# Earlier second rotary half (Q/K projection, rotation, part splits, stacking), interleaved output projection, and the FFN input remainder shared between GpSimd and VectorE

A Trainium2 kernel in raw Bass, reviewed for correctness before it was run.

## The reference

~~~python
import numpy as np
import jax
import jax.numpy as jnp
def _softmax(x, axis=-1):
    return jax.nn.softmax(x, axis=axis)
def _gelu(x):
    return jax.nn.gelu(x, approximate=True)
def _silu(x):
    return jax.nn.silu(x)
def _sigmoid(x):
    return jax.nn.sigmoid(x)
def _layernorm(x, axis=-1, eps=1e-05):
    m = jnp.mean(x, axis=axis, keepdims=True)
    v = jnp.var(x, axis=axis, keepdims=True)
    return (x - m) / jnp.sqrt(v + eps)
def _scatter_add(tgt, idx, src, axis=0):
    return tgt.at[idx].add(src)
def _segment_sum(src, seg, n):
    return jax.ops.segment_sum(src, seg, n)
kernel_name = 'mk_adaln_d1_jaxref_r4_2e6611'
def setup_inputs(seed: int=0):
    np.random.seed(seed)
    _w = jnp.asarray
    def _L0_attn_setup():
        import jax, jax.numpy as jnp
        import numpy as np
        DIM = 256
        NUM_HEADS = 16
        HD = DIM // NUM_HEADS
        ROPE_DIM = 64
        ROPE_BASE = 10000.0
        def _apply_rope(t):
            D = t.shape[-1]
            N = t.shape[2]
            pos = jnp.arange(N, dtype=t.dtype)
            inv = 1.0 / ROPE_BASE ** (jnp.arange(0, D, 2, dtype=t.dtype) / D)
            freqs = pos[:, None] * inv[None, :]
            cos = jnp.cos(freqs)[None, None]
            sin = jnp.sin(freqs)[None, None]
            e = t[..., 0::2]
            o = t[..., 1::2]
            eo = e * cos - o * sin
            oo = e * sin + o * cos
            return jnp.stack([eo, oo], axis=-1).reshape(t.shape)
        key = jax.random.key(seed)
        ks = jax.random.split(key, 5)
        B, N = (2, 512)
        s = 0.02
        return {'x': jax.random.normal(ks[0], (B, N, DIM), dtype=jnp.float32), 'qkv_w': jax.random.normal(ks[1], (3 * DIM, DIM), dtype=jnp.float32) * s, 'qkv_b': jax.random.normal(ks[2], (3 * DIM,), dtype=jnp.float32) * s, 'proj_w': jax.random.normal(ks[3], (DIM, DIM), dtype=jnp.float32) * s, 'proj_b': jax.random.normal(ks[4], (DIM,), dtype=jnp.float32) * s}
    _L0_attn_in = _L0_attn_setup()
    def _L0_ffn_setup():
        import jax, jax.numpy as jnp
        import numpy as np
        H = 256
        M = 128
        E = 16
        TOP_K = 4
        N_GROUP = 4
        TOPK_GROUP = 2
        SCALE = 2.5
        B, S = (2, 256)
        def _gate(x2d, gate_kernel, gate_bias):
            n = x2d.shape[0]
            logits = jnp.dot(x2d.astype(jnp.float32), gate_kernel.astype(jnp.float32))
            scores = jax.nn.sigmoid(logits)
            scores_for_choice = scores + gate_bias
            group_scores = scores_for_choice.reshape(n, N_GROUP, E // N_GROUP)
            top2 = jax.lax.top_k(group_scores, k=2)[0]
            group_sum = jnp.sum(top2, axis=-1)
            group_idx = jax.lax.top_k(group_sum, k=TOPK_GROUP)[1]
            group_mask = jnp.zeros_like(group_sum).at[jnp.arange(n)[:, None], group_idx].set(1.0)
            score_mask = jnp.repeat(group_mask[:, :, None], E // N_GROUP, axis=2).reshape(n, E)
            masked_scores = jnp.where(score_mask > 0, scores_for_choice, 0.0)
            topk_weight, topk_idx = jax.lax.top_k(masked_scores, k=TOP_K)
            topk_weight = topk_weight / (jnp.sum(topk_weight, axis=-1, keepdims=True) + 1e-20)
            topk_weight = topk_weight * SCALE
            return (topk_idx, topk_weight)
        key = jax.random.key(seed)
        ks = jax.random.split(key, 9)
        sc_h = 1.0 / np.sqrt(H)
        sc_m = 1.0 / np.sqrt(M)
        return {'hidden_states': jax.random.normal(ks[0], (B, S, H), jnp.float32), 'gate_kernel': jax.random.normal(ks[1], (H, E), jnp.float32) * sc_h, 'gate_bias': jax.random.normal(ks[2], (E,), jnp.float32) * 0.01, 'w_gate': jax.random.normal(ks[3], (E, H, M), jnp.float32) * sc_h, 'w_up': jax.random.normal(ks[4], (E, H, M), jnp.float32) * sc_h, 'w_down': jax.random.normal(ks[5], (E, M, H), jnp.float32) * sc_m, 'sw_gate': jax.random.normal(ks[6], (H, 2 * M), jnp.float32) * sc_h, 'sw_up': jax.random.normal(ks[7], (H, 2 * M), jnp.float32) * sc_h, 'sw_down': jax.random.normal(ks[8], (2 * M, H), jnp.float32) * (1.0 / np.sqrt(2 * M))}
    _L0_ffn_in = _L0_ffn_setup()
    _L0_c = _w((lambda *s: np.random.randn(*s).astype(np.float32) * 0.05)(16, 256))
    _L0_wmod = _w((lambda *s: np.random.randn(*s).astype(np.float32) * 0.05)(256, 6 * 256) * 256 ** (-0.5))
    _d = {'L0_attn_x': _L0_attn_in['x'], 'L0_attn_qkv_w': _L0_attn_in['qkv_w'], 'L0_attn_qkv_b': _L0_attn_in['qkv_b'], 'L0_attn_proj_w': _L0_attn_in['proj_w'], 'L0_attn_proj_b': _L0_attn_in['proj_b'], 'L0_ffn_gate_kernel': _L0_ffn_in['gate_kernel'], 'L0_ffn_gate_bias': _L0_ffn_in['gate_bias'], 'L0_ffn_w_gate': _L0_ffn_in['w_gate'], 'L0_ffn_w_up': _L0_ffn_in['w_up'], 'L0_ffn_w_down': _L0_ffn_in['w_down'], 'L0_ffn_sw_gate': _L0_ffn_in['sw_gate'], 'L0_ffn_sw_up': _L0_ffn_in['sw_up'], 'L0_ffn_sw_down': _L0_ffn_in['sw_down'], 'L0_c': _L0_c, 'L0_wmod': _L0_wmod}
    _x0 = _d['L0_attn_x']
    _d['L0_attn_x'] = jax.random.normal(jax.random.fold_in(jax.random.key(seed), 1), (16, 512, 256), dtype=_x0.dtype)
    del _x0
    return _d
def reference(L0_attn_x, L0_attn_qkv_w, L0_attn_qkv_b, L0_attn_proj_w, L0_attn_proj_b, L0_ffn_gate_kernel, L0_ffn_gate_bias, L0_ffn_w_gate, L0_ffn_w_up, L0_ffn_w_down, L0_ffn_sw_gate, L0_ffn_sw_up, L0_ffn_sw_down, L0_c, L0_wmod):
    def _L0_attn_ref(x, qkv_w, qkv_b, proj_w, proj_b):
        import jax, jax.numpy as jnp
        import numpy as np
        DIM = 256
        NUM_HEADS = 16
        HD = DIM // NUM_HEADS
        ROPE_DIM = 64
        ROPE_BASE = 10000.0
        def _apply_rope(t):
            D = t.shape[-1]
            N = t.shape[2]
            pos = jnp.arange(N, dtype=t.dtype)
            inv = 1.0 / ROPE_BASE ** (jnp.arange(0, D, 2, dtype=t.dtype) / D)
            freqs = pos[:, None] * inv[None, :]
            cos = jnp.cos(freqs)[None, None]
            sin = jnp.sin(freqs)[None, None]
            e = t[..., 0::2]
            o = t[..., 1::2]
            eo = e * cos - o * sin
            oo = e * sin + o * cos
            return jnp.stack([eo, oo], axis=-1).reshape(t.shape)
        B, N, C = x.shape
        H, D = (NUM_HEADS, HD)
        scale = D ** (-0.5)
        qkv = x @ qkv_w.T + qkv_b
        qkv = qkv.reshape(B, N, 3, H, D).transpose(2, 0, 3, 1, 4)
        q, k, v = (qkv[0], qkv[1], qkv[2])
        q = jnp.concatenate([_apply_rope(q[..., :ROPE_DIM]), q[..., ROPE_DIM:]], axis=-1)
        k = jnp.concatenate([_apply_rope(k[..., :ROPE_DIM]), k[..., ROPE_DIM:]], axis=-1)
        attn = jnp.einsum('bhnd,bhmd->bhnm', q, k) * scale
        attn = jax.nn.softmax(attn, axis=-1)
        out = jnp.einsum('bhnm,bhmd->bhnd', attn, v)
        out = out.transpose(0, 2, 1, 3).reshape(B, N, C)
        return out @ proj_w.T + proj_b
    def _L0_ffn_ref(hidden_states, gate_kernel, gate_bias, w_gate, w_up, w_down, sw_gate, sw_up, sw_down):
        import jax, jax.numpy as jnp
        import numpy as np
        H = 256
        M = 128
        E = 16
        TOP_K = 4
        N_GROUP = 4
        TOPK_GROUP = 2
        SCALE = 2.5
        B, S = (2, 256)
        def _gate(x2d, gate_kernel, gate_bias):
            n = x2d.shape[0]
            logits = jnp.dot(x2d.astype(jnp.float32), gate_kernel.astype(jnp.float32))
            scores = jax.nn.sigmoid(logits)
            scores_for_choice = scores + gate_bias
            group_scores = scores_for_choice.reshape(n, N_GROUP, E // N_GROUP)
            top2 = jax.lax.top_k(group_scores, k=2)[0]
            group_sum = jnp.sum(top2, axis=-1)
            group_idx = jax.lax.top_k(group_sum, k=TOPK_GROUP)[1]
            group_mask = jnp.zeros_like(group_sum).at[jnp.arange(n)[:, None], group_idx].set(1.0)
            score_mask = jnp.repeat(group_mask[:, :, None], E // N_GROUP, axis=2).reshape(n, E)
            masked_scores = jnp.where(score_mask > 0, scores_for_choice, 0.0)
            topk_weight, topk_idx = jax.lax.top_k(masked_scores, k=TOP_K)
            topk_weight = topk_weight / (jnp.sum(topk_weight, axis=-1, keepdims=True) + 1e-20)
            topk_weight = topk_weight * SCALE
            return (topk_idx, topk_weight)
        orig_shape = hidden_states.shape
        x = hidden_states.reshape(-1, orig_shape[-1])
        topk_idx, topk_weight = _gate(x, gate_kernel, gate_bias)
        onehot = (topk_idx[:, :, None] == jnp.arange(E)[None, None, :]).astype(topk_weight.dtype)
        combine = jnp.einsum('nke,nk->ne', onehot, topk_weight)
        g = jnp.einsum('nh,ehm->enm', x, w_gate)
        u = jnp.einsum('nh,ehm->enm', x, w_up)
        inter = jax.nn.silu(g) * u
        y_e = jnp.einsum('enm,emh->enh', inter, w_down)
        y = jnp.einsum('ne,enh->nh', combine, y_e)
        shared = jnp.dot(jax.nn.silu(jnp.dot(x, sw_gate)) * jnp.dot(x, sw_up), sw_down)
        return (y + shared).reshape(orig_shape)
    x = L0_attn_x
    mod = (_silu(L0_c) @ L0_wmod).reshape(L0_c.shape[0], 6, 1, -1)
    sa, ca, ga, sb, cb, gb = (mod[:, 0], mod[:, 1], mod[:, 2], mod[:, 3], mod[:, 4], mod[:, 5])
    ga = (2 * (ga >= 0) - 1) * jnp.maximum(jnp.abs(ga), 0.25)
    gb = (2 * (gb >= 0) - 1) * jnp.maximum(jnp.abs(gb), 0.25)
    h = _layernorm(x, axis=-1) * (1 + ca) + sa
    x = x + ga * _L0_attn_ref(h, L0_attn_qkv_w, L0_attn_qkv_b, L0_attn_proj_w, L0_attn_proj_b)
    h = _layernorm(x, axis=-1) * (1 + cb) + sb
    x = x + gb * _L0_ffn_ref(h, L0_ffn_gate_kernel, L0_ffn_gate_bias, L0_ffn_w_gate, L0_ffn_w_up, L0_ffn_w_down, L0_ffn_sw_gate, L0_ffn_sw_up, L0_ffn_sw_down)
    return x
_drawn_inputs = setup_inputs
def setup_inputs(seed=0):
    import zlib
    import numpy as np
    out = dict(_drawn_inputs(seed))
    spreads = {}
    factors = {'L0_attn_qkv_w': 8.0,
     'L0_attn_qkv_b': 7.368,
     'L0_attn_proj_w': 6.954,
     'L0_attn_proj_b': 12.203}
    for name, (base, spread) in spreads.items():
        noise = np.random.default_rng([zlib.crc32(name.encode()), seed]).standard_normal(out[name].shape)
        drawn = base * np.exp(spread * noise) if base else spread * noise
        out[name] = jnp.asarray(drawn.astype(out[name].dtype))
    for name, factor in factors.items():
        out[name] = (out[name] * factor).astype(out[name].dtype)
    return out
~~~

## The kernel before

This version passed the check below.

Parts that the change does not touch are left out, as marked.

~~~python
from contextlib import ExitStack
import numpy as np
import concourse.bass as bass
from concourse import mybir
F32 = mybir.dt.float32
F32R = mybir.dt.float32r
BF16 = mybir.dt.bfloat16
ALU = mybir.AluOpType
ACT = mybir.ActivationFunctionType
AX = mybir.AxisListType
P = 128
NB, N, C = 16, 512, 256
H, HD = 16, 16
HALF = HD // 2
E, M = 16, 128
SLOTS = E + 2
TT = N // P
CT = C // P
Q4 = H // 4
LN_EPS = 1e-5
TOPK_EPS = 1e-20
ROUTE_SCALE = 2.5
GATE_MIN = 0.25
SM_SCALE = float(HD) ** -0.5
CONST_DMAS = 11
SENTINEL = -3.0e38
Q_PART = (0, 0, 1, 1, 0, 2)
K_PART = (0, 1, 0, 1, 2, 0)
GROUPS = len(Q_PART)
ROWS = GROUPS * HD
SHIFT_ROWS = 2
SA, CA, GA, GPB, SB, CB, GB = range(0, 14, 2)
MODS = 14
PAIRS = H * TT // 2
RING = PAIRS + 2
TILES = H * TT
GRP = TILES // 4
LN_STEPS = 3 * TT + 1
ROPE_STEPS = 12
PART_STEPS = 8
NORM_STEPS = 4
RT_STEPS = 32
STACK_DMAS = 2 * 2 * GROUPS
SHARED = SLOTS - E
MAX_SLOTS = range(1, 8)
EXP_GROUPS = {8: 4, 9: 3, 10: 3, 11: 3, 12: 3}
FOLDED = 2
FOLD_SLOTS = MAX_SLOTS[:-1]
ROWS_SLOT = MAX_SLOTS[-1] + 1
FOLD_STEPS = 5
LOAD_X = 3
LN1_STATS, LN1_ROWS, LN1_TURN, LN1_SPLIT = 9, 10, 11, 12
TAIL = 13
VW = HD + 1
def build(nc, x, cT, wmod, wqkv, qkb, vb, pw, pb, gk, gb, wffn, cosT, sinT, ident_in, tri_in, out):
    ctx = ExitStack()
    with ctx:
        def sb(name, shape, dt=F32):
            return ctx.enter_context(nc.sbuf_tensor(name, shape, dt))
        def sem(name):
            return ctx.enter_context(nc.semaphore(name))
# ... lines 62 to 106 left out
        cd = nc.dram_tensor("combine_rows", [E, N], F32, kind="Internal").ap()
        S4 = ctx.enter_context(nc.psum_tensor("S4", [P, 4, N], F32))
        S = [S4[:, i, :] for i in range(4)]
        G = ctx.enter_context(nc.psum_tensor("G", [P, N], F32))
        U = ctx.enter_context(nc.psum_tensor("U", [P, N], F32))
        Y = [ctx.enter_context(nc.psum_tensor(f"Y{i}", [P, N], F32)) for i in range(2)]
        O = S[3]
# ... lines 114 to 125 left out
        v_heads = [v_s[:, t, 0:H * VW].rearrange("p (h d) -> p h d", h=H) for t in range(TT)]
        scratch = on[:, :, :].rearrange("p q n -> p (q n)")
        at = [0]
        def cut(*shape):
# ... lines 130 to 142 left out
        comb = cut(TT, E)
        c_raw = hf[:, 0, 0:CT * NB]
        c_tanh, c_silu = nrm[:, 0:CT * NB], nrm[:, CT * NB:2 * CT * NB]
        gate_mag, gate_sgn = nrm[:, 2 * CT * NB:2 * CT * NB + 2 * NB], nrm[:, 2 * CT * NB + 2 * NB:2 * CT * NB + 4 * NB]
        hft = hf[:, :, :].rearrange("p c n -> p (c n)").rearrange("p (t c) -> p t c", t=TT)
        stage = [x2[:, :, :].rearrange("p t c -> p (t c)"), ff[:, :, :].rearrange("p a n -> p (a n)")]
        def upper(ap):
# ... lines 150 to 156 left out
        s_whi = sem("s_whi")
        s_wlo = sem("s_wlo")
        s_xln = sem("s_xln")
        s_xres = sem("s_xres")
        s_ln1, s_ln2 = sem("s_ln1"), sem("s_ln2")
        s_rstd1, s_rstd2 = sem("s_rstd1"), sem("s_rstd2")
        s_ht1, s_ht2 = sem("s_ht1"), sem("s_ht2")
        s_he1, s_he2 = sem("s_he1"), sem("s_he2")
        s_hs1 = sem("s_hs1")
        s_hh2, s_hs2 = sem("s_hh2"), sem("s_hs2")
        s_qk = sem("s_qk")
        s_v = sem("s_v")
        s_vb = sem("s_vb")
        s_rope = sem("s_rope")
        s_pa = sem("s_pa")
        s_pp = sem("s_pp")
        s_stk = sem("s_stk")
        s_smx = sem("s_smx")
        s_ra = sem("s_ra")
# ... lines 176 to 181 left out
        s_pv = sem("s_pv")
        s_nm = sem("s_nm")
        s_pj = sem("s_pj")
        s_ae = sem("s_ae")
        s_at = sem("s_at")
        s_rs = sem("s_rs")
# ... lines 188 to 251 left out
        def _(sp):
# ... lines 253 to 313 left out
            def iteration(b, first=False, last=False):
                f = b - 1
                for e in range(0 if first else 1, SLOTS):
# ... lines 317 to 323 left out
                        sp.dma_start(stage[e % 2][:, 0:768], wffn[e]).then_inc(s_stage[e % 2], 16)
                    elif 3 <= e + 1 < E:
                        load_cb(f, e + 1)
                    if e == LOAD_X and not last:
                        load_x_ln(b, first)
                    if e == LN1_TURN:
                        load_x_res(b, last)
                    if e == TAIL and not last:
                        stack(b + 1, 0)
                    if e == TAIL + 2 and not last:
                        stack(b + 1, 1)
                combine_rows(b)
                if not first:
                    store(f)
                keep_residual(b, first)
            sp.dma_start(xa[:, :, :], x_t[0]).then_inc(s_xln, 16)
            sp.dma_start(wqkv_v, wqkv.rearrange("(c p) n -> p c n", p=P)).then_inc(s_wq, 16)
            sp.dma_start(wmod_v, wmod.rearrange("(c p) n -> p c n", p=P)).then_inc(s_wmod, 16)
            for dst, src in ((c_raw.rearrange("p (c b) -> p c b", c=CT), cT.rearrange("(c p) b -> p c b", p=P)),
# ... lines 343 to 346 left out
                             (tri[:, :], tri_in.partition_broadcast(P)),
                             (qkb_s[:, :], qkb), (pb_s[:, :], pb), (pw_s[:, :, :], pw)):
                sp.dma_start(dst, src).then_inc(s_const, 16)
            stack(0, 0)
# ... lines 351 to 360 left out
        def _(pool):
            def combine(f, e):
                pool.wait_ge(s_fd, 2 * SLOTS * f + 2 * e + 1)
                if e < SHARED:
                    pool.nop(nofuse=True)
                    pool.tensor_scalar(ff[:, e % 2, :], ff[:, e % 2, :], 0.5, None,
                                       ALU.mult).then_inc(s_fp, 1)
                else:
                    x = e - SHARED
                    pool.wait_ge(s_cb[x % 3], 16 * cb_uses[x % 3] * f + 16 * (x // 3 + 1))
                    pool.tensor_tensor(ff[:, e % 2, :], ff[:, e % 2, :], cb[:, x % 3, :],
                                       ALU.mult).then_inc(s_fp, 1)
            def in_low(f, e):
                pool.wait_ge(s_ih, SLOTS * f + e + 1)
                if e or later(f):
                    pool.wait_ge(s_dn, SLOTS * f + e)
                pool.tensor_tensor(in_lo[:, :], ff[:, e % 2, :], in_hi[:, :].bitcast(F32),
                                   ALU.subtract).then_inc(s_fp, 1)
            def remainders(n, t, which):
                for r in range(2):
                    k = PART_STEPS * n + 4 * t + 2 * which + r
                    pool.wait_ge(s_pa, k + 1)
                    dst = rope_a[r] if which == 0 else parts[t][:, 2, r, :]
                    pool.tensor_tensor(dst, rope_a[r], parts[t][:, which, r, :], ALU.subtract).then_inc(s_pp, 1)
            def rstd(n, s_ln, ve, r, s_r):
                pool.wait_ge(s_ln, LN_STEPS * n + 2 * TT + 1)
                pool.tensor_tensor(r[:, :], ve[:, :], mhalf[:, :], ALU.pow).then_inc(s_r, 1)
            def h_low(b):
                for c in range(CT):
                    pool.wait_ge(s_hh2, 2 * b + c + 1)
                    pool.tensor_tensor(h_lo[:, c, :], hf[:, c, :], h_hi[:, c, :].bitcast(F32),
                                       ALU.subtract).then_inc(s_hs2, 1)
            def weights_lo(e):
                pool.wait_ge(s_whi, 2 * e + 1)
                st = stage[e % 2]
                pool.tensor_tensor(wgu_lo[:, e, :, :, :].rearrange("p a c m -> p (a c m)"), st[:, 0:512],
                                   wgu_hi[:, e, :, :, :].rearrange("p a c m -> p (a c m)").bitcast(F32),
                                   ALU.subtract).then_inc(s_wlo, 1)
                pool.wait_ge(s_whi, 2 * e + 2)
                pool.tensor_tensor(wd_lo[:, e, :], st[:, 512:768],
                                   wd_hi[:, e, :].bitcast(F32), ALU.subtract).then_inc(s_wlo, 1)
            def iteration(b, first=False, last=False):
                f = b - 1
                for e in range(0 if first else 1, SLOTS):
                    if first:
                        weights_lo(e)
                    if e == SLOTS - 1:
                        h_low(b)
                    if not first:
                        combine(f, e)
                    if not last:
                        if e == LN1_ROWS:
                            rstd(b + 1, s_ln1, ve1, rstd1, s_rstd1)
                        if e == TAIL:
                            remainders(b + 1, 0, 0)
                        if e == TAIL + 2:
                            remainders(b + 1, 1, 1)
                    if not first:
                        in_low(f, e)
                    if not last:
                        if e == TAIL:
                            remainders(b + 1, 0, 1)
                        if e == TAIL + 1:
                            remainders(b + 1, 1, 0)
                    if e == TAIL + 1:
                        rstd(b, s_ln2, ve2, rstd2, s_rstd2)
                combine(b, 0)
                in_low(b, 0)
            pool.wait_ge(s_pre, 1)
            rstd(0, s_ln1, ve1, rstd1, s_rstd1)
            for t in range(2):
                remainders(0, t, 0)
                remainders(0, t, 1)
            iteration(0, first=True)
            with pool.Fori(1, NB - 1) as b:
                iteration(b)
            iteration(NB - 1, last=True)
            for e in range(1, SLOTS):
                combine(NB - 1, e)
                in_low(NB - 1, e)
        @block.scalar
        def _(act):
            def mod(b, k):
                return modB[:, bass.ds(b * MODS + k, 1)]
            def gate_tanh(f, e):
                act.wait_ge(s_g, SLOTS * f + e + 1)
                if e >= 2 or later(f):
                    act.wait_ge(s_fp, 2 * SLOTS * f + 2 * e - 2)
                act.activation(ff[:, e % 2, :], G[:, :], ACT.Tanh, scale=0.5).then_inc(s_th, 1)
            def in_high(f, e):
                act.wait_ge(s_fd, 2 * SLOTS * f + 2 * e + 2)
# ... lines 452 to 463 left out
            def exp_group(b, g):
                for j in range(4):
                    s = 4 * g + j
                    act.wait_ge(s_st, TILES * b + s + 1)
                    if j == 0 and g >= 2:
                        act.wait_ge(s_pv, GRP * b + g - 1)
                    act.activation(pt[:, g % 2, j, :], S[s % 3], ACT.Exp, scale=SM_SCALE).then_inc(s_ex, 1)
            def h_evac(n, banks, s_ht, s_he, scale, bias):
                for c in range(CT):
                    act.wait_ge(s_ht, 2 * n + 2)
                    act.activation(hf[:, c, :], banks[c], ACT.Identity, scale=mod(n, scale + c),
                                   bias=mod(n, bias + c)).then_inc(s_he, 1)
            def part_copies(n, t, which):
                for r in range(2):
                    if which == 0:
                        act.wait_ge(s_rope, ROPE_STEPS * n + 6 * t + 3 * (r + 1))
                    else:
                        act.wait_ge(s_pp, PART_STEPS * n + 4 * t + r + 1)
                    act.activation(parts[t][:, which, r, :], rope_a[r], ACT.Copy).then_inc(s_pa, 1)
            def proj_evac(b):
                for c in range(CT):
                    act.wait_ge(s_pj, 2 * b + c + 1)
                    act.activation(hf[:, c, :], S[2 + c], ACT.Identity, scale=mod(b, GA + c),
                                   bias=mod(b, GPB + c)).then_inc(s_ae, 1)
            def logits_copy(b):
                act.wait_ge(s_lg, 2 * b + 1)
                act.copy(nrm[0:E, :], S[2][0:E, :]).then_inc(s_la, 1)
            def router_tanh(b):
                act.wait_ge(s_lg, 2 * b + 2)
                if later(b):
                    act.wait_ge(s_rt, RT_STEPS * b)
                act.activation(rv[:, :, :].rearrange("p t e -> p (t e)"), S[3][:, 0:TT * E], ACT.Tanh,
                               scale=0.5).then_inc(s_la, 1)
            def combine_copy(f):
                act.wait_ge(s_ct, f + 1)
                act.copy(nrm[0:E, :], S[0][0:E, :]).then_inc(s_ce, 1)
            def y_evac(f):
                act.wait_ge(s_dn, SLOTS * (f + 1))
                for c in range(CT):
                    act.activation(hf[:, c, :], Y[c][:, :], ACT.Copy, scale=mod(f, GB + c)).then_inc(s_ye, 1)
            def h_high(b, first):
                act.wait_ge(s_he2, 2 * b + 2)
                if not first:
                    act.wait_ge(s_u, SLOTS * b)
                for c in range(CT):
                    act.activation(h_hi[:, c, :], hf[:, c, :], ACT.Copy).then_inc(s_hh2, 1)
            def weights_hi(e):
                act.wait_ge(s_stage[e % 2], 16 * (e // 2 + 1))
                st = stage[e % 2]
# ... lines 513 to 515 left out
            def iteration(b, first=False, last=False):
                f = b - 1
                for e in range(0 if first else 1, SLOTS):
                    if e == LN1_TURN and not last:
                        h_evac(b + 1, (G[:, :], U[:, :]), s_ht1, s_he1, CA, SA)
                    gs = groups_of.get(e, [])
                    if e == LN1_TURN:
# ... lines 523 to 525 left out
                        weights_hi(e)
                    else:
                        gate_tanh(f, e)
                    for j in range(len(folded.get(e, []))):
                        copy_pair(b, e, j)
                    for g in gs[1:3] if e == LN1_TURN else gs[0:3]:
                        exp_group(b, g)
                    if e == TAIL and not last:
                        part_copies(b + 1, 0, 0)
                    if e == TAIL + 2 and not last:
                        part_copies(b + 1, 1, 1)
                    if e == TAIL + 2:
                        h_evac(b, S[2:4], s_ht2, s_he2, CB, SB)
                    if e == SLOTS - 1:
                        h_high(b, first)
                    if not first:
                        in_high(f, e)
                    if e == TAIL + 3:
                        logits_copy(b)
                    for g in gs[3:]:
                        exp_group(b, g)
                    if e == TAIL:
                        if not last:
                            part_copies(b + 1, 0, 1)
                        proj_evac(b)
                    if e == TAIL + 1 and not last:
                        part_copies(b + 1, 1, 0)
                    if e == TAIL + 3:
                        router_tanh(b)
                if not first:
                    y_evac(f)
                gate_tanh(b, 0)
                combine_copy(b)
                in_high(b, 0)
            act.wait_ge(s_const, 16 * CONST_DMAS)
            act.activation(c_tanh, c_raw, ACT.Tanh, scale=0.5).then_inc(s_cact, 1)
            act.wait_ge(s_pre, PRE_STEPS)
            h_evac(0, S[0:2], s_ht1, s_he1, CA, SA)
            for t in range(2):
                part_copies(0, t, 0)
                part_copies(0, t, 1)
            iteration(0, first=True)
            with act.Fori(1, NB - 1) as b:
                iteration(b)
            iteration(NB - 1, last=True)
            for e in range(1, SLOTS):
                gate_tanh(NB - 1, e)
                in_high(NB - 1, e)
            y_evac(NB - 1)
        @block.tensor
        def _(pe):
            def split_mm(out_ap, w_hi, w_lo, x_hi, x_lo, first, last):
                pe.matmul(out_ap, w_hi, x_hi, start=first, stop=False)
                pe.matmul(out_ap, w_hi, x_lo, start=False, stop=False)
                return pe.matmul(out_ap, w_lo, upper(x_hi), start=False, stop=last)
            def gate(f, e, turned=False):
                if e == 0:
                    pe.wait_ge(s_hs2, 2 * f + 2)
                if e or later(f):
                    pe.wait_ge(s_fd, 2 * SLOTS * f + 2 * e - 1)
                if e == LN1_TURN and turned:
                    pe.wait_ge(s_he1, 2 * f + 6)
                for c in range(CT):
                    mm = split_mm(G[:, :], wgu_hi[:, e, 0, c, :], wgu_lo[:, e, 0, c, :],
                                  h_hi[:, c, :], h_lo[:, c, :], c == 0, c == CT - 1)
                mm.then_inc(s_g, 1)
            def up(f, e):
                if e or later(f):
                    pe.wait_ge(s_fd, 2 * SLOTS * f + 2 * e)
                for c in range(CT):
                    mm = split_mm(U[:, :], wgu_hi[:, e, 1, c, :], wgu_lo[:, e, 1, c, :],
                                  h_hi[:, c, :], h_lo[:, c, :], c == 0, c == CT - 1)
                mm.then_inc(s_u, 1)
            def down(f, e, halves=range(CT)):
                for c in halves:
                    if c == 0:
                        pe.wait_ge(s_ih, SLOTS * f + e + 1)
                        pe.wait_ge(s_fp, 2 * SLOTS * f + 2 * e + 2)
                    mm = split_mm(Y[c][:, :], wd_hi[:, e, c * P:(c + 1) * P], wd_lo[:, e, c * P:(c + 1) * P],
                                  in_hi[:, :], in_lo[:, :], e == 0, e == SLOTS - 1)
                    if c == CT - 1:
                        mm.then_inc(s_dn, 1)
            def max_item(b, item):
                kind, k = item
# ... lines 610 to 623 left out
                if kind == "pair":
                    for j in range(2):
                        h, q = divmod(2 * k + j, TT)
                        mm = pe.matmul(banks[j], qs[0:ROWS, h, q * P:(q + 1) * P], ks[0:ROWS, h, :],
                                       start=True, stop=True)
                    mm.then_inc(s_smx, 1)
                else:
                    pe.wait_ge(s_mm, 4 * b + 2 * k + 2)
                    for part in range(2):
                        mm = pe.transpose(S[3].bitcast(BF16)[0:32, part * P:(part + 1) * P],
                                          m12[:, k, part, :], ident_b[:, :])
                    mm.then_inc(s_smx, 1)
            def scores_times_v(b, g):
                quad, kt = divmod(g, TT)
# ... lines 638 to 652 left out
            def times_v(b, g, heads=range(4)):
                quad, kt = divmod(g, TT)
                if g == 0 and 0 in heads:
                    pe.wait_ge(s_rd, ring_dve * (b + 1))
                if kt == 0 and quad and 0 in heads:
                    pe.wait_ge(s_nm, NORM_STEPS * Q4 * b + NORM_STEPS * (quad - 1) + 1)
                for j in heads:
                    h = 4 * quad + j
                    pe.wait_ge(s_ex, TILES * b + 4 * g + j + 1)
                    mm = pe.matmul(O[32 * j:32 * j + 32, :], v_s[:, kt, h * VW:h * VW + 32], pt[:, g % 2, j, :],
                                   start=(kt == 0), stop=(kt == TT - 1))
                if 3 in heads:
                    mm.then_inc(s_pv, 1)
            def h_transposes(src, banks, s_ht):
                for c in range(CT):
                    for t in range(TT):
                        mm = pe.transpose(banks[c][:, t * P:(t + 1) * P], src[:, t, c * P:(c + 1) * P], ident[:, :])
                    mm.then_inc(s_ht, 1)
            def qk(n, t):
                if t == 0:
                    pe.wait_ge(s_hs1, 4 * n + 4)
                else:
                    pe.wait_ge(s_rope, ROPE_STEPS * n + 6)
                for r in range(2):
                    col = (2 * t + r) * P
                    for c in range(CT):
                        mm = split_mm(S[r], wqkv_hi[:, c, col:col + P], wqkv_lo[:, c, col:col + P],
                                      h1_hi[:, c, :], h1_lo[:, c, :], c == 0, c == CT - 1)
                    mm.then_inc(s_qk, 1)
            def v_proj(n):
                pe.wait_ge(s_rope, ROPE_STEPS * n + 12)
                for t in range(TT):
                    o = S[t // 2][:, (t % 2) * C:(t % 2 + 1) * C]
                    tok = slice(t * P, (t + 1) * P)
                    for c in range(CT):
                        pe.matmul(o, h1_hi[:, c, tok], wqkv_hi[:, c, 2 * C:], start=(c == 0), stop=False)
                        pe.matmul(o, h1_lo[:, c, tok], wqkv_hi[:, c, 2 * C:], start=False, stop=False)
                        mm = pe.matmul(o, upper(h1_hi[:, c, tok]), wqkv_lo[:, c, 2 * C:],
                                       start=False, stop=(c == CT - 1))
                    if t % 2:
                        mm.then_inc(s_v, 1)
            def projection(b):
                pe.wait_ge(s_nm, NORM_STEPS * Q4 * (b + 1))
                for c in range(CT):
                    for quad in range(Q4):
                        mm = pe.matmul(S[2 + c], pw_s[:, quad, c * P:(c + 1) * P], on[:, quad, :],
                                       start=(quad == 0), stop=(quad == Q4 - 1))
                    mm.then_inc(s_pj, 1)
            def back_transposes(src, banks, s_t):
                for t in range(TT):
                    for c in range(CT):
                        o = (t % 2) * C + c * P
                        mm = pe.transpose(banks[t // 2][:, o:o + P], src[:, c, t * P:(t + 1) * P], ident[:, :])
                    if t % 2:
                        mm.then_inc(s_t, 1)
            def logits(b):
                pe.wait_ge(s_he2, 2 * b + 2)
                for c in range(CT):
                    mm = pe.matmul(S[2][0:E, :], gk_s[:, c, :], hf[:, c, :], start=(c == 0), stop=(c == CT - 1))
                mm.then_inc(s_lg, 1)
            def logit_transposes(b):
                pe.wait_ge(s_la, 2 * b + 1)
                pe.nop(nofuse=True)
                for t in range(TT):
                    mm = pe.transpose(S[3][:, t * E:(t + 1) * E], nrm[0:E, t * P:(t + 1) * P], ident[0:E, 0:E])
                mm.then_inc(s_lg, 1)
            def combine_transposes(f):
                pe.wait_ge(s_rt, RT_STEPS * (f + 1))
                for t in range(TT):
                    mm = pe.transpose(S[0][0:E, t * P:(t + 1) * P], comb[:, t, :], ident[:, :])
                mm.then_inc(s_ct, 1)
            def iteration(b, first=False, last=False):
                f = b - 1
                for e in range(0 if first else 1, SLOTS):
                    items = ring_of.get(e, [])
                    gs = groups_of.get(e, [])
                    if e == LN1_TURN and not last:
                        pe.wait_ge(s_ln1, LN_STEPS * (b + 2))
                        if not first:
# ... lines 732 to 737 left out
                    if e != LN1_TURN or last:
                        for g in gs[0:1]:
                            scores_times_v(b, g)
                    for item in items[0:1]:
                        max_item(b, item)
                    if e == TAIL:
                        times_v(b, GRP - 1)
                        if not last:
                            qk(b + 1, 0)
                    if e == TAIL + 1 and not last:
                        qk(b + 1, 1)
                    if not first:
                        up(f, e)
                    if e == TAIL + 2 and not last:
                        v_proj(b + 1)
                    for item in items[1:2]:
                        max_item(b, item)
                    for g in gs[1:2]:
                        scores_times_v(b, g)
                    if not first:
                        down(f, e - 1, range(CT)[0:1])
                    if e == TAIL + 3:
                        logits(b)
                    for item in items[2:3]:
                        max_item(b, item)
                    for g in gs[2:3]:
                        scores_times_v(b, g)
                    if not first:
                        down(f, e - 1, range(CT)[1:])
                    for item in items[3:]:
                        max_item(b, item)
                    for g in gs[3:]:
                        scores_times_v(b, g)
                    if e == TAIL:
                        projection(b)
                    if e == TAIL + 1:
                        pe.wait_ge(s_ae, 2 * b + 2)
                        back_transposes(hf, S[2:4], s_at)
                    if e == TAIL + 2:
                        pe.wait_ge(s_ln2, LN_STEPS * (b + 1))
                        h_transposes(hft, S[2:4], s_ht2)
                    if e == TAIL + 3:
                        logit_transposes(b)
                if not first:
# ... lines 782 to 789 left out
            def y_back(f, combines):
                pe.wait_ge(s_ce, combines)
                pe.wait_ge(s_ye, 2 * f + 2)
                back_transposes(hf, S[0:2], s_yt)
            pe.wait_ge(s_wmod, 16)
            pe.wait_ge(s_pre, SILU_STEPS)
            for k in range(6 * CT):
                for c in range(CT):
                    mm = pe.matmul(S[2][:, k * NB:(k + 1) * NB], wmod_v[:, c, k * P:(k + 1) * P],
                                   c_silu[:, c * NB:(c + 1) * NB], start=(c == 0), stop=(c == CT - 1))
            mm.then_inc(s_modp, 1)
            pe.wait_ge(s_ln1, LN_STEPS)
            h_transposes(xa, S[0:2], s_ht1)
            pe.wait_ge(s_pre, PRE_STEPS)
            qk(0, 0)
            qk(0, 1)
            v_proj(0)
            iteration(0, first=True)
# ... lines 808 to 818 left out
        def _(dve):
# ... lines 820 to 863 left out
            def split_maxima(b, half):
                m = mx[:, 32 * half:32 * half + 32]
                dve.tensor_copy(m12[:, half, 0, :], m).then_inc(s_mm, 1)
                dve.wait_ge(s_mm, 4 * b + 2 * half + 1)
                dve.tensor_tensor(m12[:, half, 1, :], m, m12[:, half, 0, :], ALU.subtract).then_inc(s_mm, 1)
            def norm(b, quad):
                k = NORM_STEPS * Q4 * b + NORM_STEPS * quad
                dve.wait_ge(s_pv, GRP * b + 4 * quad + 4)
                if quad:
                    dve.wait_ge(s_nm, k)
                elif later(b):
                    dve.wait_ge(s_cdw, 16 * b)
                else:
                    dve.wait_ge(s_rope, ROPE_STEPS)
                dve.transpose(nrm[:, :], O).then_inc(s_nm, 1)
                by_token = nrm[:, :].rearrange("p (k d) -> p k d", d=32)
                dve.wait_ge(s_nm, k + 1)
                dve.reciprocal(rec[:, :], by_token[:, :, HD]).then_inc(s_nm, 1)
                dve.wait_ge(s_nm, k + 2)
                dve.tensor_tensor(by_token, by_token, rec[:, :].unsqueeze(2).broadcast_to([P, N // 32, 32]),
                                  ALU.mult).then_inc(s_nm, 1)
                dve.wait_ge(s_nm, k + 3)
                dve.transpose(on[:, quad, :], nrm[:, :]).then_inc(s_nm, 1)
            def ln_stats(n, st, mv, ve, s_ln):
                for t in range(TT):
# ... lines 889 to 895 left out
            def ln_rows(n, dst, mv, r, s_ln, s_r):
                dve.wait_ge(s_r, n + 1)
                for t in range(TT):
                    dve.tensor_scalar(dst[:, t, :], xa[:, t, :], mv[:, t, 0:1], r[:, t:t + 1],
                                      ALU.subtract, ALU.mult).then_inc(s_ln, 1)
            def split_h1(n):
                for c in range(CT):
                    dve.wait_ge(s_he1, 2 * n + c + 1)
                    dve.tensor_copy(h1_hi[:, c, :], hf[:, c, :]).then_inc(s_hs1, 1)
                for c in range(CT):
                    dve.wait_ge(s_hs1, 4 * n + c + 1)
                    dve.tensor_tensor(h1_lo[:, c, :], hf[:, c, :], h1_hi[:, c, :].bitcast(F32),
                                      ALU.subtract).then_inc(s_hs1, 1)
            def rope(n, t):
                b0, b1 = qkb_s[:, 2 * t:2 * t + 1], qkb_s[:, 2 * t + 1:2 * t + 2]
                k = 6 * t
                for r in range(2):
                    c0, c1, op = ((cos_s, sin_s, ALU.subtract), (sin_s, cos_s, ALU.add))[r]
                    dve.wait_ge(s_qk, 4 * n + 2 * t + 1)
                    if t:
                        dve.wait_ge(s_pp, PART_STEPS * n + 3 + r)
                    dve.scalar_tensor_tensor(rope_a[r], S[0], b0, c0[:, :], ALU.add,
                                             ALU.mult).then_inc(s_rope, 1)
# ... lines 919 to 921 left out
                    elif later(n):
                        dve.wait_ge(s_nm, NORM_STEPS * Q4 * n)
                    dve.scalar_tensor_tensor(rope_b, S[1], b1, c1[:, :], ALU.add,
                                             ALU.mult).then_inc(s_rope, 1)
# ... lines 926 to 1016 left out
            def iteration(b, first=False, last=False):
                f = b - 1
                for e in range(0 if first else 1, SLOTS):
                    items = ring_of.get(e, [])
                    gs = groups_of.get(e, [])
                    early = [g // 4 - 1 for g in gs[0:1] if g and g % 4 == 0]
                    late = [g // 4 - 1 for g in gs[1:] if g % 4 == 0]
                    if not first:
                        gated(f, e)
                    work = maxima_of(e) if e in ring_of else []
                    for item in work[0:1]:
                        max_item(b, item)
                    if e == LN1_SPLIT and not last:
                        split_h1(b + 1)
                    for quad in early:
                        norm(b, quad)
                    if e == TAIL:
                        norm(b, Q4 - 1)
                        if not last:
                            rope(b + 1, 0)
                    if e == TAIL + 2:
                        ln_rows(b, hft, mv2, rstd2, s_ln2, s_rstd2)
                    if e == SLOTS - 1:
                        group_ranks(b)
                    if not first:
                        times_up(f, e)
                    if e == TAIL + 2 and not last:
                        v_bias(b + 1)
                    for item in work[1:]:
                        max_item(b, item)
                    for quad in late:
                        norm(b, quad)
                    if not last:
                        if e == LN1_STATS:
                            dve.wait_ge(s_xln, 16 * b + 32)
                            ln_stats(b + 1, st1, mv1, ve1, s_ln1)
                        if e == LN1_ROWS:
                            ln_rows(b + 1, xa, mv1, rstd1, s_ln1, s_rstd1)
                    if e == TAIL + 1:
                        if not last:
                            rope(b + 1, 1)
                        residual(b)
                        dve.wait_ge(s_rs, 2 * b + 2)
                        ln_stats(b, st2, mv2, ve2, s_ln2)
                    if e == TAIL + 3:
                        group_scores(b)
                pick_experts(b)
                gated(b, 0)
                times_up(b, 0)
                if first:
                    dve.nop(nofuse=True).then_inc(s_ya, 2)
                else:
                    add_y(f)
            pre = [0]
            def step(ins):
                ins.then_inc(s_pre, 1)
# ... lines 1073 to 1088 left out
            step(dve.tensor_copy(wqkv_hi[:, :, :], wqkv_v))
            step(dve.tensor_tensor(wqkv_lo[:, :, :], wqkv_v, wqkv_hi[:, :, :].bitcast(F32), ALU.subtract))
            dve.wait_ge(s_modp, 1)
            mp = S[2][:, 0:6 * CT * NB].rearrange("p (k b) -> p b k", b=NB)
            tab = modB[:, :].rearrange("p (b k) -> p b k", k=MODS)
            for chunk, (dst, plus) in enumerate(((SA, 0.0), (CA, 1.0), (GA, 0.0), (SB, 0.0), (CB, 1.0), (GB, 0.0))):
                step(dve.tensor_scalar(tab[:, :, dst:dst + 2], mp[:, :, 2 * chunk:2 * chunk + 2], plus, None,
                                       ALU.add))
            for dst in (GA, GB):
                g = tab[:, :, dst:dst + 2]
                mag, sgn = (v.rearrange("p (b k) -> p b k", k=2) for v in (gate_mag, gate_sgn))
# ... lines 1100 to 1119 left out
SILU_STEPS = 7
PRE_STEPS = SILU_STEPS + 2 + 6 + 10 + 1
# ... lines 1122 to 1145 left out
def kernel(**inputs):
# ... lines 1147 to 1150 left out
    args = {k: nc.dram_tensor(k, v.shape, F32, kind="ExternalInput").ap() for k, v in arrays.items()}
    out = nc.dram_tensor("out", (NB, N, C), F32, kind="ExternalOutput").ap()
# ... lines 1153 to 1156 left out
~~~

## The change

The change takes work off the critical stretch at the end of each batch trip. The K half of the next batch's Q/K projection, with its rotation, part copies and remainders, moves from slots `TAIL + 1` and `TAIL + 2` into `TAIL` and `TAIL + 1`, placed between the two halves of the output projection so that PE, VectorE and ScalarE overlap. The low part of the FFN input is split: GpSimd computes channel half 0 and VectorE half 1, each with its own semaphore. The first FFN gate matmul and the `hf` overwrite in `y_evac` wait on both.

~~~diff
--- before.py
+++ after.py
@@ -162,9 +162,10 @@
         s_rstd1, s_rstd2 = sem("s_rstd1"), sem("s_rstd2")
         s_ht1, s_ht2 = sem("s_ht1"), sem("s_ht2")
         s_he1, s_he2 = sem("s_he1"), sem("s_he2")
         s_hs1 = sem("s_hs1")
-        s_hh2, s_hs2 = sem("s_hh2"), sem("s_hs2")
+        s_hh2 = sem("s_hh2")
+        s_hs2 = [sem("s_hs2p"), sem("s_hs2v")]
         s_qk = sem("s_qk")
         s_v = sem("s_v")
         s_vb = sem("s_vb")
         s_rope = sem("s_rope")
@@ -329,9 +330,9 @@
                     if e == LN1_TURN:
                         load_x_res(b, last)
                     if e == TAIL and not last:
                         stack(b + 1, 0)
-                    if e == TAIL + 2 and not last:
+                    if e == TAIL + 1 and not last:
                         stack(b + 1, 1)
                 combine_rows(b)
                 if not first:
                     store(f)
@@ -385,12 +386,11 @@
             def rstd(n, s_ln, ve, r, s_r):
                 pool.wait_ge(s_ln, LN_STEPS * n + 2 * TT + 1)
                 pool.tensor_tensor(r[:, :], ve[:, :], mhalf[:, :], ALU.pow).then_inc(s_r, 1)
             def h_low(b):
-                for c in range(CT):
-                    pool.wait_ge(s_hh2, 2 * b + c + 1)
-                    pool.tensor_tensor(h_lo[:, c, :], hf[:, c, :], h_hi[:, c, :].bitcast(F32),
-                                       ALU.subtract).then_inc(s_hs2, 1)
+                pool.wait_ge(s_hh2, 2 * b + 1)
+                pool.tensor_tensor(h_lo[:, 0, :], hf[:, 0, :], h_hi[:, 0, :].bitcast(F32),
+                                   ALU.subtract).then_inc(s_hs2[0], 1)
             def weights_lo(e):
                 pool.wait_ge(s_whi, 2 * e + 1)
                 st = stage[e % 2]
                 pool.tensor_tensor(wgu_lo[:, e, :, :, :].rearrange("p a c m -> p (a c m)"), st[:, 0:512],
@@ -403,25 +403,24 @@
                 f = b - 1
                 for e in range(0 if first else 1, SLOTS):
                     if first:
                         weights_lo(e)
+                    if not first:
+                        combine(f, e)
                     if e == SLOTS - 1:
                         h_low(b)
-                    if not first:
-                        combine(f, e)
                     if not last:
                         if e == LN1_ROWS:
                             rstd(b + 1, s_ln1, ve1, rstd1, s_rstd1)
                         if e == TAIL:
                             remainders(b + 1, 0, 0)
-                        if e == TAIL + 2:
+                        if e == TAIL + 1:
                             remainders(b + 1, 1, 1)
                     if not first:
                         in_low(f, e)
                     if not last:
                         if e == TAIL:
                             remainders(b + 1, 0, 1)
-                        if e == TAIL + 1:
                             remainders(b + 1, 1, 0)
                     if e == TAIL + 1:
                         rstd(b, s_ln2, ve2, rstd2, s_rstd2)
                 combine(b, 0)
@@ -479,13 +478,12 @@
                         act.wait_ge(s_rope, ROPE_STEPS * n + 6 * t + 3 * (r + 1))
                     else:
                         act.wait_ge(s_pp, PART_STEPS * n + 4 * t + r + 1)
                     act.activation(parts[t][:, which, r, :], rope_a[r], ACT.Copy).then_inc(s_pa, 1)
-            def proj_evac(b):
-                for c in range(CT):
-                    act.wait_ge(s_pj, 2 * b + c + 1)
-                    act.activation(hf[:, c, :], S[2 + c], ACT.Identity, scale=mod(b, GA + c),
-                                   bias=mod(b, GPB + c)).then_inc(s_ae, 1)
+            def proj_evac(b, c):
+                act.wait_ge(s_pj, 2 * b + c + 1)
+                act.activation(hf[:, c, :], S[2 + c], ACT.Identity, scale=mod(b, GA + c),
+                               bias=mod(b, GPB + c)).then_inc(s_ae, 1)
             def logits_copy(b):
                 act.wait_ge(s_lg, 2 * b + 1)
                 act.copy(nrm[0:E, :], S[2][0:E, :]).then_inc(s_la, 1)
             def router_tanh(b):
@@ -496,11 +494,12 @@
                                scale=0.5).then_inc(s_la, 1)
             def combine_copy(f):
                 act.wait_ge(s_ct, f + 1)
                 act.copy(nrm[0:E, :], S[0][0:E, :]).then_inc(s_ce, 1)
-            def y_evac(f):
+            def y_evac(f, splits):
                 act.wait_ge(s_dn, SLOTS * (f + 1))
                 for c in range(CT):
+                    act.wait_ge(s_hs2[c], splits)
                     act.activation(hf[:, c, :], Y[c][:, :], ACT.Copy, scale=mod(f, GB + c)).then_inc(s_ye, 1)
             def h_high(b, first):
                 act.wait_ge(s_he2, 2 * b + 2)
                 if not first:
@@ -531,12 +530,10 @@
                     for g in gs[1:3] if e == LN1_TURN else gs[0:3]:
                         exp_group(b, g)
                     if e == TAIL and not last:
                         part_copies(b + 1, 0, 0)
-                    if e == TAIL + 2 and not last:
+                    if e == TAIL + 1 and not last:
                         part_copies(b + 1, 1, 1)
-                    if e == TAIL + 2:
-                        h_evac(b, S[2:4], s_ht2, s_he2, CB, SB)
                     if e == SLOTS - 1:
                         h_high(b, first)
                     if not first:
                         in_high(f, e)
@@ -546,15 +543,18 @@
                         exp_group(b, g)
                     if e == TAIL:
                         if not last:
                             part_copies(b + 1, 0, 1)
-                        proj_evac(b)
-                    if e == TAIL + 1 and not last:
-                        part_copies(b + 1, 1, 0)
+                        proj_evac(b, 0)
+                        if not last:
+                            part_copies(b + 1, 1, 0)
+                        proj_evac(b, 1)
+                    if e == TAIL + 2:
+                        h_evac(b, S[2:4], s_ht2, s_he2, CB, SB)
                     if e == TAIL + 3:
                         router_tanh(b)
                 if not first:
-                    y_evac(f)
+                    y_evac(f, b + 1)
                 gate_tanh(b, 0)
                 combine_copy(b)
                 in_high(b, 0)
             act.wait_ge(s_const, 16 * CONST_DMAS)
@@ -570,18 +570,19 @@
             iteration(NB - 1, last=True)
             for e in range(1, SLOTS):
                 gate_tanh(NB - 1, e)
                 in_high(NB - 1, e)
-            y_evac(NB - 1)
+            y_evac(NB - 1, NB)
         @block.tensor
         def _(pe):
             def split_mm(out_ap, w_hi, w_lo, x_hi, x_lo, first, last):
                 pe.matmul(out_ap, w_hi, x_hi, start=first, stop=False)
                 pe.matmul(out_ap, w_hi, x_lo, start=False, stop=False)
                 return pe.matmul(out_ap, w_lo, upper(x_hi), start=False, stop=last)
             def gate(f, e, turned=False):
                 if e == 0:
-                    pe.wait_ge(s_hs2, 2 * f + 2)
+                    pe.wait_ge(s_hs2[0], f + 1)
+                    pe.wait_ge(s_hs2[1], f + 1)
                 if e or later(f):
                     pe.wait_ge(s_fd, 2 * SLOTS * f + 2 * e - 1)
                 if e == LN1_TURN and turned:
                     pe.wait_ge(s_he1, 2 * f + 6)
@@ -690,15 +691,15 @@
                         mm = pe.matmul(o, upper(h1_hi[:, c, tok]), wqkv_lo[:, c, 2 * C:],
                                        start=False, stop=(c == CT - 1))
                     if t % 2:
                         mm.then_inc(s_v, 1)
-            def projection(b):
-                pe.wait_ge(s_nm, NORM_STEPS * Q4 * (b + 1))
-                for c in range(CT):
-                    for quad in range(Q4):
-                        mm = pe.matmul(S[2 + c], pw_s[:, quad, c * P:(c + 1) * P], on[:, quad, :],
-                                       start=(quad == 0), stop=(quad == Q4 - 1))
-                    mm.then_inc(s_pj, 1)
+            def projection(b, c):
+                if c == 0:
+                    pe.wait_ge(s_nm, NORM_STEPS * Q4 * (b + 1))
+                for quad in range(Q4):
+                    mm = pe.matmul(S[2 + c], pw_s[:, quad, c * P:(c + 1) * P], on[:, quad, :],
+                                   start=(quad == 0), stop=(quad == Q4 - 1))
+                mm.then_inc(s_pj, 1)
             def back_transposes(src, banks, s_t):
                 for t in range(TT):
                     for c in range(CT):
                         o = (t % 2) * C + c * P
@@ -743,10 +744,8 @@
                     if e == TAIL:
                         times_v(b, GRP - 1)
                         if not last:
                             qk(b + 1, 0)
-                    if e == TAIL + 1 and not last:
-                        qk(b + 1, 1)
                     if not first:
                         up(f, e)
                     if e == TAIL + 2 and not last:
                         v_proj(b + 1)
@@ -768,9 +767,12 @@
                         max_item(b, item)
                     for g in gs[3:]:
                         scores_times_v(b, g)
                     if e == TAIL:
-                        projection(b)
+                        projection(b, 0)
+                        if not last:
+                            qk(b + 1, 1)
+                        projection(b, 1)
                     if e == TAIL + 1:
                         pe.wait_ge(s_ae, 2 * b + 2)
                         back_transposes(hf, S[2:4], s_at)
                     if e == TAIL + 2:
@@ -905,8 +907,12 @@
                 for c in range(CT):
                     dve.wait_ge(s_hs1, 4 * n + c + 1)
                     dve.tensor_tensor(h1_lo[:, c, :], hf[:, c, :], h1_hi[:, c, :].bitcast(F32),
                                       ALU.subtract).then_inc(s_hs1, 1)
+            def h_low(b):
+                dve.wait_ge(s_hh2, 2 * b + 2)
+                dve.tensor_tensor(h_lo[:, 1, :], hf[:, 1, :], h_hi[:, 1, :].bitcast(F32),
+                                  ALU.subtract).then_inc(s_hs2[1], 1)
             def rope(n, t):
                 b0, b1 = qkb_s[:, 2 * t:2 * t + 1], qkb_s[:, 2 * t + 1:2 * t + 2]
                 k = 6 * t
                 for r in range(2):
@@ -1051,16 +1057,17 @@
                             dve.wait_ge(s_xln, 16 * b + 32)
                             ln_stats(b + 1, st1, mv1, ve1, s_ln1)
                         if e == LN1_ROWS:
                             ln_rows(b + 1, xa, mv1, rstd1, s_ln1, s_rstd1)
+                    if e == TAIL and not last:
+                        rope(b + 1, 1)
                     if e == TAIL + 1:
-                        if not last:
-                            rope(b + 1, 1)
                         residual(b)
                         dve.wait_ge(s_rs, 2 * b + 2)
                         ln_stats(b, st2, mv2, ve2, s_ln2)
                     if e == TAIL + 3:
                         group_scores(b)
+                h_low(b)
                 pick_experts(b)
                 gated(b, 0)
                 times_up(b, 0)
                 if first:
~~~

## The check

The check is the build for the chip, then a run in the instruction-level simulator with its race detector on. The run must end, and the outputs must be finite and agree with the reference within bounds. The ways it can end:

A. it passes
B. a data race: two accesses to the same memory (SBUF, PSUM or DRAM) that nothing orders, a PSUM bank conflict among them
C. a semaphore race: a wait that different increments can meet, or an increment or clear that is not ordered with a wait and can change what the wait sees
D. deadlock or hang: instructions wait on each other for ever, whether the build finds the cycle, the simulator stops, or the run times out
E. NaN or inf turns up in an output or on the way
F. wrong values: finite, but they differ from the reference by more than the check allows
G. a read of memory that was never written or still holds another tile's data, or an access out of bounds
H. the build refuses the kernel: no space, an operand or instruction that the hardware rules do not allow, or a check of the builder such as low-precision accumulation
I. the chip stops the program with an error

## The review, before the run

Slots run to 17, with `TAIL` = 13. Write n = b+1 and f = b-1.

**`TAIL` wait cycle (highest risk).**
- PE: `times_v`, `qk(n,0)`, `up(f,13)`, `down(f,12)`, `projection(b,0)`, `qk(n,1)`, `projection(b,1)`.
- DVE: `gated`, `norm(b,3)`, `rope(n,0)`, `times_up(f,13)`, `rope(n,1)`.
- ACT: tanh, copies (0,0), `in_high`, copies (0,1), `proj_evac 0`, copies (1,0), `proj_evac 1`.
- Pool: `combine`, rem(0,0), `in_low`, rem(0,1), rem(1,0).

`rope(n,1)` waits `s_pp` at 8n+3 and 8n+4, which is rem(0,1). That follows copies (0,1) and `in_low(f,13)`, and both need `times_up(f,13)`, earlier on DVE. `qk(n,1)` waits `s_rope` 12n+6, supplied by `rope(n,0)`. Copies (1,0) wait 12n+9 and 12n+12 and sit behind `proj_evac 0`, which needs only `projection(b,0)`. No cycle. In slot 14, copies (1,1) wait `s_pp` 8n+5 and 8n+6, which Pool issued in slot 13.

**Increment order.** `s_pa` and `s_pp` still rise as (0,0), (0,1), (1,0), (1,1), eight per batch, each from one engine. Pool's new rem(1,0) sits under `if e == TAIL`. `s_pj` and `s_ae` still give two per batch in channel order.

**PSUM.**
- `qk(n,1)` rewrites S[0] and S[1] only after all six steps of `rope(n,0)`.
- The exps that read S[0..2] are done because `times_v` waits `s_ex`.
- `projection(b,0)` waits for all 16 norm steps, so O = S[3] is free.
- ACT may read S[2] while PE writes S[3]; these are different banks.
- `back_transposes` still waits `s_ae` 2b+2.

**Rotary scratch.** `rope_a[r]` is rewritten after its last remainder. `rope_b` seems to share `nrm`, judging by the `s_nm` and `s_rope` waits. `norm(b,3)` precedes it on DVE, and `logits_copy` at slot 16 follows copies (1,0), which waited for 12n+12. The allocation of `parts` is not shown. If it overlays `pt`, its old readers finished before `s_qk`. An overlay on `on` would clash with `projection(b,1)`, but nothing visible suggests one.

**`h_lo`.** Pool writes half 0 after `s_hh2` 2b+1; DVE writes half 1 after 2b+2. ACT's `h_high` first waits `s_u` at `SLOTS * b`, so the old gate and up reads are over. `gate(b,0)` waits `s_hs2[0]` and `s_hs2[1]` at b+1. Each has one producer adding one per batch, so no count can be met by the other engine.

**`hf` reuse.** Formerly Pool's program order plus `s_dn` protected `hf` from `y_evac`. DVE's read of half 1 is not covered by that chain. The new `act.wait_ge(s_hs2[c], splits)` covers it, with `splits` = b+1 in the loop and 16 at the end, both reachable. DVE's `h_low` follows `times_up(f,17)` and precedes `pick_experts` and `gated(b,0)`, so neither PE's gate nor ACT's `y_evac` waits on something behind itself. `proj_evac` overwrites `hf` after `split_h1`, because PE waited `s_hs1` before `qk(n,0)`.

**`h_evac` after `in_high(f,15)`.** It needs `s_ht2`, which PE issues at the end of slot 15 without needing anything later from ACT. `logits` at slot 16 waits `s_he2`.

**SP.** `stack(n,1)` at slot 14 follows `load_cb(f,15)`, whose buffer is freed by `combine(f,14)`. Pool runs that before rem(1,1). In the first trip, the `wffn[14]` load is issued before `stack`, so `weights_lo(14)` cannot block it.

**First and last trips.** The first trip has no FFN work for an earlier batch f, but the order is the same. In the last trip `qk`, `rope`, copies and remainders are all under `not last`, and both projection halves still run.

**Types and numerics.** DVE's subtraction uses the same form as the existing `h1_lo` split. All operands share start partitions. The arithmetic is unchanged.

Least trust: the omitted `stack` waits and the omitted placement of `parts`, since the K half now starts before `projection(b,1)`.

A 0.88, B 0.05, C 0.015, D 0.025, E 0.003, F 0.012, G 0.005, H 0.007, I 0.003

Forecast: A

## The result

The version passed the check.

## An earlier try

An earlier version of this change failed with a data race:

~~~text
RaceCondition: Single-core race (core 0)
WRITE(hf) without proper synchronization with prior op READ(hf) which is DVE instruction #386, but this WRITE is only synchronized with DVE instructions through #385.
Prior Instruction I-6670 : DVE TensorTensor wait:S[s_hh2]>=R[DVE_tmp_6543] out=[dt.float32r@h_lo_set+512:[[1024, 128], [1, 512]]] in=[dt.float32@hf_set+512:[[1024, 128], [1, 512]], dt.float32@h_hi_set+512:[[1024, 128], [1, 512]]] op=AluOpType.subtract  update:S[s_hs2v]++1
Current Instruction I-2073 : ACT Activation out=[dt.float32@hf_set+512:[[1024, 128], [1, 512]]] in=[dt.float32@Y1_set:[[512, 128], [1, 512]], 0, dt.float32@modB_set:R[Activation_tmp_2071][[224, 128], [1, 1]], 0] func=ActivationFunctionType.Copy  update:S[s_ye]++1
~~~

From that version to this one:

~~~diff
--- before.py
+++ after.py
@@ -489,21 +489,22 @@
             def router_tanh(b):
                 act.wait_ge(s_lg, 2 * b + 2)
                 if later(b):
                     act.wait_ge(s_rt, RT_STEPS * b)
                 act.activation(rv[:, :, :].rearrange("p t e -> p (t e)"), S[3][:, 0:TT * E], ACT.Tanh,
                                scale=0.5).then_inc(s_la, 1)
             def combine_copy(f):
                 act.wait_ge(s_ct, f + 1)
                 act.copy(nrm[0:E, :], S[0][0:E, :]).then_inc(s_ce, 1)
-            def y_evac(f):
+            def y_evac(f, splits):
                 act.wait_ge(s_dn, SLOTS * (f + 1))
                 for c in range(CT):
+                    act.wait_ge(s_hs2[c], splits)
                     act.activation(hf[:, c, :], Y[c][:, :], ACT.Copy, scale=mod(f, GB + c)).then_inc(s_ye, 1)
             def h_high(b, first):
                 act.wait_ge(s_he2, 2 * b + 2)
                 if not first:
                     act.wait_ge(s_u, SLOTS * b)
                 for c in range(CT):
                     act.activation(h_hi[:, c, :], hf[:, c, :], ACT.Copy).then_inc(s_hh2, 1)
             def weights_hi(e):
                 act.wait_ge(s_stage[e % 2], 16 * (e // 2 + 1))
@@ -546,37 +547,37 @@
                         proj_evac(b, 0)
                         if not last:
                             part_copies(b + 1, 1, 0)
                         proj_evac(b, 1)
                     if e == TAIL + 2:
                         h_evac(b, S[2:4], s_ht2, s_he2, CB, SB)
                     if e == TAIL + 3:
                         router_tanh(b)
                 if not first:
-                    y_evac(f)
+                    y_evac(f, b + 1)
                 gate_tanh(b, 0)
                 combine_copy(b)
                 in_high(b, 0)
             act.wait_ge(s_const, 16 * CONST_DMAS)
             act.activation(c_tanh, c_raw, ACT.Tanh, scale=0.5).then_inc(s_cact, 1)
             act.wait_ge(s_pre, PRE_STEPS)
             h_evac(0, S[0:2], s_ht1, s_he1, CA, SA)
             for t in range(2):
                 part_copies(0, t, 0)
                 part_copies(0, t, 1)
             iteration(0, first=True)
             with act.Fori(1, NB - 1) as b:
                 iteration(b)
             iteration(NB - 1, last=True)
             for e in range(1, SLOTS):
                 gate_tanh(NB - 1, e)
                 in_high(NB - 1, e)
-            y_evac(NB - 1)
+            y_evac(NB - 1, NB)
         @block.tensor
         def _(pe):
             def split_mm(out_ap, w_hi, w_lo, x_hi, x_lo, first, last):
                 pe.matmul(out_ap, w_hi, x_hi, start=first, stop=False)
                 pe.matmul(out_ap, w_hi, x_lo, start=False, stop=False)
                 return pe.matmul(out_ap, w_lo, upper(x_hi), start=False, stop=last)
             def gate(f, e, turned=False):
                 if e == 0:
                     pe.wait_ge(s_hs2[0], f + 1)
~~~

## Why

**`hf` before `y_evac` (the earlier try decides this).** Each trip, `hf` holds batch b's FFN input. Both `h_low` functions read it, and then ACT overwrites it with `Y[c]` of batch f = b-1.

- **The old wait:** `act.wait_ge(s_dn, SLOTS * (f + 1))` covers Pool's read. `down(f,17)` waits for `s_fp` at 36f+36, which is `in_low(f,17)`, and Pool's `h_low(b)` comes before that.
- **Why it does not cover DVE:** the same chain reaches DVE only through `times_up(f,17)`, because `in_high(f,17)` waits for `s_fd` at 36f+36. DVE's `h_low(b)` comes after `times_up(f,17)`.
- **What the earlier run showed:** without the new wait, the detector named ACT's write to `hf_set+512`, synchronised "only" through DVE #385, against the read at #386. Offset 512 is channel half 1. No report named half 0, which fits Pool's chain still covering it.
- **The fix:** `act.wait_ge(s_hs2[c], splits)` is the only difference between the race and the pass.

**The value of `splits`.** Inside a trip `y_evac` has f = b-1, so `f + 1` would be b, a count already reached by batch b-1's split. The same read would then be unordered. The call passes `b + 1`. After the last trip there is no newer batch, and `NB` = 16 equals f+1. The smaller value was not run.

**No cycle from the new wait.** In code order:
- ACT runs `h_high(b)` in slot 17, then `y_evac`.
- DVE runs `times_up(f,17)`, `h_low(b)`, `pick_experts`, `gated(b,0)`.

ACT at `y_evac` waits for DVE's `h_low(b)`, which waits for `h_high(b)`, and that has already been issued. Had `h_low` come after `gated(b,0)`, DVE would wait for the tanh of `gate(b,0)`, and PE would wait there for `s_hs2[1]` from an instruction behind DVE's wait. That order was not run.

**Two semaphores.** Pool alone raises `s_hs2[0]` and DVE alone `s_hs2[1]`, once per batch. `gate(b,0)` waits for b+1 on both, so one engine's increment cannot stand in for the other's.

**`h_lo` reuse.** DVE's write waits for `s_hh2` at 2b+2. After the first trip, ACT raises that only after `act.wait_ge(s_u, SLOTS * b)`, so batch f's gate and up matmuls have finished reading.

**The K half in slot `TAIL`** (n = b+1).
- DVE runs `times_up(f,13)` and then `rope(n,1)`, which waits for `s_pp` at 8n+3 and 8n+4.
- Pool raises those in `remainders(n,0,1)`, after `in_low(f,13)`.
- `in_low(f,13)` needs `in_high(f,13)`, hence `times_up(f,13)`, already ahead on DVE.

Placing `rope(n,1)` above `times_up` would close a cycle (not run). `remainders(n,1,0)` moved under `if e == TAIL` on Pool, and `part_copies(b + 1, 1, 0)` moved there on ACT, so `s_pp` and `s_pa` still count (0,0), (0,1), (1,0), (1,1).

**PSUM.** `qk(n,1)` rewrites S[0] and S[1] after `s_rope` at 12n+6, when `rope(n,0)` has read both. `projection(b,1)` writes S[3]; the `s_nm` wait in `projection(b,0)`, earlier on PE, covers the last transpose out of `O`.

**Not settled.** The pass does not show whether the `s_hs2[0]` wait in `y_evac` is needed. The waits inside `stack` and the placement of `parts` and `rope_b` are in lines left out; for them only the clean run speaks. No timing is shown, so whether the change is faster is open.

## On a chip

A simulator pass says nothing here about whether splitting `h_low` gains time on a chip. The Trainium skill's page "SBUF — State Buffer" says that a VectorE instruction with two SBUF inputs and a GpSimd instruction that reads SBUF contend for a shared port as an exclusive lock, so the two halves may run one after the other. No chip run is shown.

## The review in hindsight

The forecast was right. The deciding step was in the `hf` paragraph: "DVE's read of half 1 is not covered by that chain. The new `act.wait_ge(s_hs2[c], splits)` covers it". The earlier try failed at exactly that pair, ACT's write of half 1 against DVE's read, so the review found the hazard the change creates and the line that closes it.

It also checked that the new wait makes no cycle, by placing DVE's `h_low` after `times_up(f,17)` and before `pick_experts` and `gated(b,0)`. The order of the copies and remainders in `TAIL` was worked out with counts that match the code. It did not say why `splits` must be b+1 and not `f + 1`; it gave the value, which is correct, and said that it is reachable. Its least trust went to lines left out, which it could not read; the run raised nothing there.

## What to carry to other kernels

When part of an instruction's work moves to another engine, look for every later write whose ordering relied on the first engine's program order. Check that each such write is still ordered after the moved read: in the earlier try the read already raised `s_hs2v`, and `hf` raced because `y_evac` did not wait for it. Work out the wait value from the batch whose data is being read, which may be one ahead of the batch the waiting function is named for. Then check that the new wait's producer does not sit behind something that depends on the waiter.
